# Operand waits of the score matmuls, the engine that makes the first head's low key part, and the order of vector work at the end of attention

A Trainium2 kernel in raw Bass, reviewed for correctness before it was run.

## The reference

~~~python
import numpy as np
import jax
import jax.numpy as jnp
def _softmax(x, axis=-1):
    return jax.nn.softmax(x, axis=axis)
def _gelu(x):
    return jax.nn.gelu(x, approximate=True)
def _silu(x):
    return jax.nn.silu(x)
def _sigmoid(x):
    return jax.nn.sigmoid(x)
def _layernorm(x, axis=-1, eps=1e-05):
    m = jnp.mean(x, axis=axis, keepdims=True)
    v = jnp.var(x, axis=axis, keepdims=True)
    return (x - m) / jnp.sqrt(v + eps)
def _scatter_add(tgt, idx, src, axis=0):
    return tgt.at[idx].add(src)
def _segment_sum(src, seg, n):
    return jax.ops.segment_sum(src, seg, n)
kernel_name = 'mk_xattn_ffn_d1_seqx_r2_40f416'
def setup_inputs(seed: int=0):
    np.random.seed(seed)
    _w = jnp.asarray
    def _rec_inputs():
        import jax
        import jax.numpy as jnp
        _rk = jax.random.key(seed)
        x = 7.22e-05 + 1 * jax.random.normal(jax.random.fold_in(_rk, 1), (4, 1024, 1024), jnp.float32)
        _lenS = 1024 - jax.random.randint(jax.random.fold_in(_rk, 7), (4,), 0, max(1, 1024 // 4) + 1, jnp.int32)
        _lenS2 = 1024 - jax.random.randint(jax.random.fold_in(_rk, 8), (4,), 0, max(1, 1024 // 4) + 1, jnp.int32)
        _ctx_2048P = jax.random.normal(jax.random.fold_in(_rk, 11), (4, 16, 1024), jnp.float32)
        _ctx_2048c = jax.random.dirichlet(jax.random.fold_in(_rk, 511), 0.3 * jnp.ones((16,), jnp.float32), (4, 1024))
        _ctx_2048t = jnp.einsum('bsk,bkd->bsd', _ctx_2048c, _ctx_2048P)
        _ctx_2048t = _ctx_2048t * jax.lax.rsqrt(jnp.mean(jnp.square(_ctx_2048t)) + 1e-12) * 0.953939
        ctx_2048 = 4.13588e-05 + 0.999923 * (_ctx_2048t + 0.3 * jax.random.normal(jax.random.fold_in(_rk, 611), (4, 1024, 1024), jnp.float32))
        return (x, ctx_2048)
    x, ctx_2048 = _rec_inputs()
    def _L0_xattn_setup():
        import jax, jax.numpy as jnp
        import numpy as np
        N_HEAD = 8
        key = jax.random.key(seed)
        k1, k2, k3 = jax.random.split(key, 3)
        B, D, L = (4, 512, 1024)
        q = jax.random.normal(k1, (B, D, L), dtype=jnp.float32)
        k = jax.random.normal(k2, (B, D, L), dtype=jnp.float32)
        v = jax.random.normal(k3, (B, D, L), dtype=jnp.float32)
        gamma = jnp.ones((), dtype=jnp.float32)
        return {'q': q, 'k': k, 'v': v, 'gamma': gamma}
    _L0_xattn_all = _L0_xattn_setup()
    _L0_xattn_in = {k: v for k, v in _L0_xattn_all.items() if k in ('gamma',)}
    del _L0_xattn_all
    def _L0_ffn_setup():
        import jax, jax.numpy as jnp
        import numpy as np
        B, S, D, K, R = (4, 1024, 1024, 8, 64)
        key = jax.random.key(seed)
        ks = jax.random.split(key, 7)
        x = jax.random.normal(ks[0], (B, S, D), dtype=jnp.float32)
        U = jax.random.normal(ks[1], (K, D, R), dtype=jnp.float32) * 0.02
        V = jax.random.normal(ks[2], (K, R, D), dtype=jnp.float32) * 0.02
        W1 = jax.random.normal(ks[3], (D, D), dtype=jnp.float32) * 0.02
        b1 = jnp.zeros((D,), dtype=jnp.float32)
        W2 = jax.random.normal(ks[4], (D, K), dtype=jnp.float32) * 0.02
        b2 = jnp.zeros((K,), dtype=jnp.float32)
        return {'x': x, 'U': U, 'V': V, 'W1': W1, 'b1': b1, 'W2': W2, 'b2': b2}
    _L0_ffn_all = _L0_ffn_setup()
    _L0_ffn_in = {k: v for k, v in _L0_ffn_all.items() if k in ('U', 'V', 'W1', 'b1', 'W2', 'b2')}
    del _L0_ffn_all
    return {'x': x, 'ctx_2048': ctx_2048, 'L0_xattn_gamma': _L0_xattn_in['gamma'], 'L0_ffn_U': _L0_ffn_in['U'], 'L0_ffn_V': _L0_ffn_in['V'], 'L0_ffn_W1': _L0_ffn_in['W1'], 'L0_ffn_b1': _L0_ffn_in['b1'], 'L0_ffn_W2': _L0_ffn_in['W2'], 'L0_ffn_b2': _L0_ffn_in['b2']}
def reference(x, ctx_2048, L0_xattn_gamma, L0_ffn_U, L0_ffn_V, L0_ffn_W1, L0_ffn_b1, L0_ffn_W2, L0_ffn_b2):
    import jax
    import jax.numpy as jnp
    def _L0_xattn_ref(q, k, v, gamma):
        import jax, jax.numpy as jnp
        import numpy as np
        N_HEAD = 8
        B, Dq, Lq = q.shape
        Dv, Lk = (v.shape[-2], v.shape[-1])
        h = N_HEAD
        dq = Dq // h
        dv = Dv // h
        qh = q.reshape(B, h, dq, Lq)
        kh = k.reshape(B, h, dq, Lk)
        vh = v.reshape(B, h, dv, Lk)
        scale = 1.0 / jnp.sqrt(jnp.asarray(dq, dtype=q.dtype))
        qk = jnp.einsum('bhdq,bhdl->bhql', qh, kh) * scale
        sm = jax.nn.softmax(qk, axis=-1)
        ret = jnp.einsum('bhql,bhdl->bhdq', sm, vh)
        ret = ret.reshape(B, Dv, Lq)
        return gamma * ret
    def _L0_ffn_ref(x, U, V, W1, b1, W2, b2):
        import jax, jax.numpy as jnp
        import numpy as np
        B, S, D, K, R = (4, 1024, 1024, 8, 64)
        h = jax.nn.relu(jnp.einsum('bsd,de->bse', x, W1) + b1)
        alpha = jax.nn.softmax(jnp.einsum('bse,ek->bsk', h, W2) + b2, axis=-1)
        vx = jnp.einsum('krd,bsd->bskr', V, x)
        uvx = jnp.einsum('kdr,bskr->bskd', U, vx)
        out = jnp.einsum('bsk,bskd->bsd', alpha, uvx)
        return out
    x = x + _L0_xattn_ref(_layernorm(x, axis=-1), ctx_2048, ctx_2048, L0_xattn_gamma)
    x = x + _L0_ffn_ref(_layernorm(x, axis=-1), L0_ffn_U, L0_ffn_V, L0_ffn_W1, L0_ffn_b1, L0_ffn_W2, L0_ffn_b2)
    return x
_drawn_inputs = setup_inputs
def setup_inputs(seed=0):
    import zlib
    import numpy as np
    out = dict(_drawn_inputs(seed))
    spreads = {'L0_ffn_b1': (0.0, 2.0), 'L0_ffn_b2': (0.0, 2.0)}
    factors = {'L0_ffn_W1': 7.582, 'L0_ffn_W2': 6.308}
    for name, (base, spread) in spreads.items():
        noise = np.random.default_rng([zlib.crc32(name.encode()), seed]).standard_normal(out[name].shape)
        drawn = base * np.exp(spread * noise) if base else spread * noise
        out[name] = jnp.asarray(drawn.astype(out[name].dtype))
    for name, factor in factors.items():
        out[name] = (out[name] * factor).astype(out[name].dtype)
    return out
~~~

## The kernel before

This version passed the check below.

Parts that the change does not touch are left out, as marked.

~~~python
from contextlib import ExitStack
import concourse.bass as bass
from concourse import mybir
F32 = mybir.dt.float32
F32R = mybir.dt.float32r
ALU = mybir.AluOpType
ACT = mybir.ActivationFunctionType
AX_X = mybir.AxisListType.X
P = 128
BANK = 512
FIRST = 4
EPS = 1e-5
class SbufMap:
    def __init__(self, nc, offset):
        self.nc, self.at = nc, offset
    def tensor(self, name, shape, dtype=F32):
        size = 4
        for n in shape[1:]:
            size *= n
        got = self.nc.alloc_sbuf_tensor_at(name, shape, dtype, offset=self.at)
        self.at += (size + 31) // 32 * 32
        assert self.at <= self.nc.sbuf_usable_end, name
        return got
def as_f32(tile):
    return tile.bitcast(F32)
def interleave(big, small, lead, rate):
# ... lines 27 to 35 left out
def attention(nc, sem, x, ctx, ctx_t, gamma, x1, scratch, shared):
    rows, L = x.shape
    heads = rows // P
    JB = L // P
    HALF = JB // 2
    assert L == 2 * BANK and HALF * P == BANK
    place = SbufMap(nc, shared["loaded_end"])
    pt_hi, pt_lo = [], []
    for b in range(2):
        pt_hi.append(place.tensor(f"pt_hi{b}", [P, JB, BANK], F32R))
        pt_lo.append(place.tensor(f"pt_lo{b}", [P, JB, BANK], F32R))
    assert place.at == shared["first_at"]
    q_hi, q_lo, k_hi, k_lo = ([place.tensor(f"{name}0", [P, L], F32R)] for name in ("q_hi", "q_lo", "k_hi", "k_lo"))
    for name, tiles in (("q_hi", q_hi), ("q_lo", q_lo), ("k_hi", k_hi), ("k_lo", k_lo)):
        tiles.append(place.tensor(f"{name}1", [P, L], F32R))
    assert place.at == shared["nt_at"] + 4 * L * 4
    x_raw = place.tensor("x_raw", [P, L])
    k_raw = place.tensor("k_raw", [P, L])
    v_raw = place.tensor("v_raw", [P, JB, P])
    q32 = place.tensor("q32", [P, L])
# ... lines 56 to 58 left out
    probs = [place.tensor(f"probs{b}", [P, L]) for b in range(2)]
    gain_row = [place.tensor(f"gain_row{b}", [P, BANK]) for b in range(2)]
    scaled = [place.tensor(f"scaled{b}", [P, BANK]) for b in range(2)]
    top = SbufMap(nc, shared["top_at"])
    x1_out = [top.tensor(f"x1_out{b}", [P, BANK]) for b in range(2)]
    first_mean_var = [place.tensor(f"first_mean_var{k}", [P, 2]) for k in range(FIRST)]
    first_var_eps = [place.tensor(f"first_var_eps{k}", [P, 1]) for k in range(FIRST)]
    first_rstd = [place.tensor(f"first_rstd{k}", [P, 1]) for k in range(FIRST)]
    gamma_col = place.tensor("gamma_col", [P, 1])
    stats = [place.tensor(f"stats{b}", [P, 12]) for b in range(2)]
# ... lines 69 to 76 left out
    ident, minus_half, zero_col = shared["ident"], shared["minus_half"], shared["zero_col"]
    scores, turned0, turned1, attended = shared["scores"], shared["turned0"], shared["turned1"], shared["attended"]
    first_turned = shared["turned"]
    s_gamma = sem("s_gamma")
    s_x_in, s_k_in, s_v_in, s_res_in = sem("s_x_in"), sem("s_k_in"), sem("s_v_in"), sem("s_res_in")
    s_pre = shared["s_pre"]
    s_stat, s_stats, s_var, s_qscale, s_q32 = (sem("s_stat"), sem("s_stats"), sem("s_var"), sem("s_qscale"),
                                               sem("s_q32"))
    s_qhi, s_qlo, s_ksplit, s_vsplit = sem("s_qhi"), sem("s_qlo"), sem("s_ksplit"), sem("s_vsplit")
    s_scores, s_max, s_exp = sem("s_scores"), sem("s_max"), sem("s_exp")
    s_turn0, s_turn1 = sem("s_turn0"), sem("s_turn1")
# ... lines 88 to 91 left out
    s_x1, s_const = shared["s_x1"], shared["s_const"]
    s_f_in = [sem(f"s_f_in{k}") for k in range(FIRST)]
    s_f_stat, s_f_stats, s_f_var, s_f_rstd = sem("s_f_stat"), sem("s_f_stats"), sem("s_f_var"), sem("s_f_rstd")
    s_f_n = [sem(f"s_f_n{k}") for k in range(FIRST)]
    s_turn, s_hi, s_lo = shared["s_turn"], shared["s_hi"], shared["s_lo"]
    s_w_first = shared["s_w_first"]
    first_n = shared["first_n"]
    def first_place(u):
        return slice(None), slice(u % 2 * 4, u % 2 * 4 + 4), slice(u // 2 * P, (u // 2 + 1) * P)
    def over_heads(eng, slot):
        slot(0, 0, 0, True, False)
        slot(1, JB, 1, False, False)
        with eng.Fori(1, heads // 2 - 1) as pair:
            slot(pair * 2, pair * (2 * JB), 0, False, False)
            slot(pair * 2 + 1, pair * (2 * JB) + JB, 1, False, False)
        slot(heads - 2, (heads - 2) * JB, 0, False, False)
        slot(heads - 1, (heads - 1) * JB, 1, False, True)
        return heads, heads * JB
    def sync(sp):
# ... lines 111 to 114 left out
        def load_k(h):
            sp.dma_start(k_raw[:], ctx[rows_of(h), :]).then_inc(s_k_in, 16)
        def load_v(h):
            sp.dma_start(v_raw[:], ctx_t[rows_of(h), :].rearrange("p (b d) -> p b d", d=P)).then_inc(s_v_in, 16)
# ... lines 119 to 127 left out
        def store_x1(h, b):
            sp.wait_ge(s_added, h * 2 + b + 1)
            sp.dma_start(x1[rows_of(h), b * BANK:(b + 1) * BANK], x1_out[b][:]).then_inc(s_x1[b], 16)
        def load_first(n):
            sp.wait_ge(s_scores, n)
            for b in range(2):
                sp.wait_ge(s_x1[b], 16 * len(first_n))
            for k, tile in enumerate(first_n):
                sp.dma_start(tile[:], x1[bass.ts(k, P), :]).then_inc(s_f_in[k], 16)
        def preload_weights(count):
# ... lines 138 to 141 left out
        def slot(h, n, parity, first, last):
# ... lines 143 to 155 left out
            if more:
                sp.wait_ge(s_ksplit, h * 2 + 4)
                load_k(h + 2)
                sp.wait_ge(s_q32, h + 2)
# ... lines 160 to 172 left out
        load_x(1)
        sp.wait_ge(s_ksplit, 2)
        load_k(1)
        h, _ = over_heads(sp, slot)
# ... lines 177 to 179 left out
    def gpsimd(pool):
        def scale_of_queries(h, b):
            pool.wait_ge(s_var, h + 1)
            nc.gpsimd.tensor_tensor(q_scale[b][:], var_scaled[b][:], minus_half[:], ALU.pow).then_inc(s_qscale, 1)
        def split_keys(h, n, b):
            pool.wait_ge(s_k_in, h * 16 + 16)
            if not (isinstance(h, int) and h < 2):
                pool.wait_ge(s_scores, n - JB)
            nc.gpsimd.tensor_tensor(k_hi[b][:], k_raw[:], zero_col[:].to_broadcast([P, L]), ALU.add).then_inc(s_ksplit, 1)
            pool.wait_ge(s_ksplit, h * 2 + 1)
            nc.gpsimd.tensor_tensor(k_lo[b][:], k_raw[:], as_f32(k_hi[b][:]), ALU.subtract).then_inc(s_ksplit, 1)
        def split_values(h, n, b):
            pool.wait_ge(s_v_in, h * 16 + 16)
            if not (isinstance(h, int) and h < 2):
                pool.wait_ge(s_pv, n - JB)
            nc.gpsimd.tensor_tensor(v_hi[b][:], v_raw[:], zero_col[:].unsqueeze(2).to_broadcast([P, JB, P]),
                                    ALU.add).then_inc(s_vsplit, 1)
            pool.wait_ge(s_vsplit, h * 2 + 1)
            nc.gpsimd.tensor_tensor(v_lo[b][:], v_raw[:], as_f32(v_hi[b][:]), ALU.subtract).then_inc(s_vsplit, 1)
        def low_queries(h, b):
            pool.wait_ge(s_qhi, h + 1)
            nc.gpsimd.tensor_tensor(q_lo[b][:], q32[:], as_f32(q_hi[b][:]), ALU.subtract).then_inc(s_qlo, 1)
        def add_residual(h, b):
            pool.wait_ge(s_scaled, h * 2 + b + 1)
            if b == 0:
                pool.wait_ge(s_res_in, h * 16 + 16)
            if not (isinstance(h, int) and h == 0):
                pool.wait_ge(s_x1[b], h * 16)
            nc.gpsimd.tensor_tensor(x1_out[b][:], x_res[:, b * BANK:(b + 1) * BANK], scaled[b][:],
                                    ALU.add).then_inc(s_added, 1)
        def first_factor(k):
            pool.wait_ge(s_f_var, k + 1)
            nc.gpsimd.tensor_tensor(first_rstd[k][:], first_var_eps[k][:], minus_half[:], ALU.pow).then_inc(s_f_rstd, 1)
        def normalise_first(k):
            pool.wait_ge(s_f_rstd, k + 1)
            nc.gpsimd.tensor_scalar(first_n[k][:], first_n[k][:], first_mean_var[k][:, 0:1], first_rstd[k][:],
                                    ALU.subtract, ALU.mult).then_inc(s_f_n[k], 1)
        def split_first_weights(n):
            raw, hi, lo = shared["first_weights"]
            pool.wait_ge(s_pre, 16 * len(shared["loads"]))
            pool.wait_ge(s_pv, n - 4)
            nc.gpsimd.tensor_tensor(hi, raw, zero_col[:].unsqueeze(2).to_broadcast([P, JB, P]), ALU.add).then_inc(s_w_first, 1)
            pool.wait_ge(s_w_first, 1)
            nc.gpsimd.tensor_tensor(lo, raw, as_f32(hi), ALU.subtract).then_inc(s_w_first, 1)
        def slot(h, n, parity, first, last):
            split_values(h, n, parity)
            if not first:
                add_residual(h - 1, 0)
            if last:
                first_factor(0)
                normalise_first(0)
                first_factor(1)
                first_factor(2)
            if not last:
                scale_of_queries(h + 1, 1 - parity)
                split_keys(h + 1, n + JB, 1 - parity)
                low_queries(h + 1, 1 - parity)
            if not first:
                add_residual(h - 1, 1)
        nc.gpsimd.memset(minus_half[:], -0.5).then_inc(s_const, 1)
        nc.gpsimd.memset(zero_col[:], 0.0).then_inc(s_const, 1)
        nc.gpsimd.memset(ident[:], 0.0).then_inc(s_const, 1)
        pool.wait_ge(s_const, 3)
        nc.gpsimd.affine_select(out=ident[:], in_=ident[:], compare_op=ALU.not_equal, fill=1.0, base=0,
                                pattern=[[-1, P]], channel_multiplier=1).then_inc(s_const, 1)
        scale_of_queries(0, 0)
        h, n = over_heads(pool, slot)
        first_factor(3)
        split_first_weights(n)
        add_residual(h - 1, 0)
        add_residual(h - 1, 1)
    def scalar(act):
        def high_probs(t, j, n, part, early):
            s_turn, s_hi = (s_turn0, s_hi0) if part == 0 else (s_turn1, s_hi1)
            half = j // HALF
            act.wait_ge(s_turn, t + 1)
            if j % HALF == 0 and not early:
                act.wait_ge(s_pv, n - JB + 4 * half + (2 if part == 0 else 4))
            src = turned0 if part == 0 else turned1[j % 2]
            col = j % HALF * P
            nc.scalar.activation(pt_hi[half][:, 4 * part:4 * part + 4, col:col + P], src[:],
                                 ACT.Copy).then_inc(s_hi, 1)
        def exps(s, j, b):
            act.wait_ge(s_max, s + 1)
            nc.scalar.activation(probs[j % 2][:], scores[j % 2][:], ACT.Exp, bias=neg_max[:, j:j + 1],
                                 accum_out=row_sum[b][:, j:j + 1]).then_inc(s_exp, 1)
        def high_queries(h, n, b):
            act.wait_ge(s_q32, h + 1)
            if not (isinstance(h, int) and h < 2):
                act.wait_ge(s_scores, n - JB)
            nc.scalar.activation(q_hi[b][:], q32[:], ACT.Copy).then_inc(s_qhi, 1)
        def slot(h, n, parity, first, last):
            for j in range(JB):
                back = (n + j - 1, (j - 1) % JB, n if j else n - JB)
                early = first or (j == 0 and isinstance(h, int) and h == 1)
                if not (first and j == 0):
                    high_probs(*back, 0, early)
                exps(n + j, j, parity)
                if not (first and j == 0):
                    high_probs(*back, 1, early)
                if j == 5 and not last:
                    high_queries(h + 1, n + JB, 1 - parity)
        act.wait_ge(s_k_in, 16)
        nc.scalar.activation(k_hi[0][:], k_raw[:], ACT.Copy).then_inc(s_ksplit, 1)
        high_queries(0, 0, 0)
        h, n = over_heads(act, slot)
        for part in range(2):
            high_probs(n - 1, JB - 1, n - JB, part, False)
        for u in range(2 * FIRST):
            act.wait_ge(s_turn, u + 1)
            nc.scalar.activation(shared["nt_hi"][first_place(u)], first_turned[u % 2], ACT.Copy).then_inc(s_hi, 1)
    def tensor(pe):
        mm = nc.tensor.matmul
        def score_products(s, j, h, b):
            if j == 0:
                pe.wait_ge(s_qlo, h + 1)
                pe.wait_ge(s_ksplit, h * 2 + 2)
            if not (isinstance(s, int) and s < 2):
                pe.wait_ge(s_exp, s - 1)
            qh, ql = q_hi[b][:, j * P:(j + 1) * P], q_lo[b][:, j * P:(j + 1) * P]
            for q, k, start, stop in ((qh, k_hi, True, False), (qh, k_lo, False, False), (ql, k_hi, False, True)):
                for c in range(2):
                    last = mm(scores[j % 2][:, c * BANK:(c + 1) * BANK], q, k[b][:, c * BANK:(c + 1) * BANK],
                              start=start, stop=stop)
            last.then_inc(s_scores, 1)
        def turns(t, j):
            def turn(i):
                if i == 0:
                    pe.wait_ge(s_exp, t + 1)
                    if not (isinstance(t, int) and t < 1):
                        pe.wait_ge(s_lo0, t)
                if i == 4 and not (isinstance(t, int) and t < 2):
                    pe.wait_ge(s_lo1, t - 1)
                dst = turned0 if i < 4 else turned1[j % 2]
                ins = pe.transpose(dst[:, i % 4, :], probs[j % 2][:, i * P:(i + 1) * P], ident[:])
                if i == 3:
                    ins.then_inc(s_turn0, 1)
                if i == 7:
                    ins.then_inc(s_turn1, 1)
            return [lambda i=i: turn(i) for i in range(JB)]
        def attended_products(h, n, half, quarter, b):
            def product(i):
                if i == 0 and quarter == 0:
                    pe.wait_ge(s_lo0, n + 4 * half + 4)
                    pe.wait_ge(s_lo1, n + 4 * half + 4)
                    if half == 0:
                        pe.wait_ge(s_vsplit, h * 2 + 2)
                    if not (isinstance(h, int) and h == 0 and half == 0):
                        pe.wait_ge(s_scaled, h * 2 + half)
                lb = 2 * quarter + i // 3
                v, pt = ((v_hi, pt_hi), (v_hi, pt_lo), (v_lo, pt_hi))[i % 3]
                ins = mm(attended[:], v[b][:, lb, :], pt[half][:, lb, :],
                         start=(quarter == 0 and i == 0), stop=(quarter == 3 and i == 5))
                if i == 5:
                    ins.then_inc(s_pv, 1)
            return [lambda i=i: product(i) for i in range(6)]
        def quarter_at(h, n, j, parity, first):
            if j >= 6:
                return attended_products(h, n, 0, j - 6, parity)
            if first:
                return []
            if j < 2:
                return attended_products(h - 1, n - JB, 0, j + 2, 1 - parity)
            return attended_products(h - 1, n - JB, 1, j - 2, 1 - parity)
        def turn_first(u):
            def turn(i):
                if i == 0:
                    pe.wait_ge(s_f_n[u // 2], 1)
                    if u == 0:
                        pe.wait_ge(s_exp, heads * JB)
                    elif u >= 2:
                        pe.wait_ge(s_lo, u - 1)
                block = u % 2 * 4 + i
# ... lines 353 to 364 left out
        for j in range(6):
            small = turns(n - 1, JB - 1) if j == 0 else turn_first(2 * j - 2) + turn_first(2 * j - 1) if j < 5 else []
            for issue in interleave(quarter_at(h, n, j, 0, False), small, 0, 2):
                issue()
    def vector(dve):
        def maxima(s, j):
            dve.wait_ge(s_scores, s + 1)
            nc.vector.tensor_reduce(neg_max[:, j:j + 1], scores[j % 2][:], AX_X, ALU.max,
                                    negate=True).then_inc(s_max, 1)
        def low_probs(t, j, part):
            s_hi, s_lo = (s_hi0, s_lo0) if part == 0 else (s_hi1, s_lo1)
            half, col = j // HALF, j % HALF * P
            dve.wait_ge(s_hi, t + 1)
            src = turned0 if part == 0 else turned1[j % 2]
            at = (slice(None), slice(4 * part, 4 * part + 4), slice(col, col + P))
            nc.vector.tensor_tensor(pt_lo[half][at], src[:], as_f32(pt_hi[half][at]),
                                    ALU.subtract).then_inc(s_lo, 1)
        def statistics(h, b, c):
            if c == 0:
                dve.wait_ge(s_x_in, h * 16 + 16)
            nc.vector.bn_stats(stats[b][:, 6 * c:6 * c + 6],
                               x_raw[:, c * BANK:(c + 1) * BANK]).then_inc(s_stat, 1)
        def variance(h, b):
            nc.vector.bn_aggr(mean_var[b][:], stats[b][:]).then_inc(s_stats, 1)
            dve.wait_ge(s_stats, h + 1)
            nc.vector.tensor_scalar(var_scaled[b][:], mean_var[b][:, 1:2], EPS, float(P),
                                    ALU.add, ALU.mult).then_inc(s_var, 1)
        def queries(h, b):
            dve.wait_ge(s_qscale, h + 1)
            if not (isinstance(h, int) and h == 0):
                dve.wait_ge(s_qlo, h)
            nc.vector.tensor_scalar(q32[:], x_raw[:], mean_var[b][:, 0:1], q_scale[b][:],
                                    ALU.subtract, ALU.mult).then_inc(s_q32, 1)
        def gains(h, half, b):
            number = h * 2 + half
# ... lines 400 to 407 left out
        def scale_attended(h, n, half):
            dve.wait_ge(s_pv, n + 4 * half + 4)
            dve.wait_ge(s_gain_in, h * 32 + (half * 16 + 16))
            if not (isinstance(h, int) and h == 0):
                dve.wait_ge(s_added, h * 2 + half - 1)
            nc.vector.tensor_tensor(scaled[half][:].rearrange("p (j a) -> p j a", j=HALF),
                                    attended[:].rearrange("p (j a) -> p j a", j=HALF),
                                    gain_row[half][:].rearrange("p (a j) -> p j a", j=HALF),
                                    ALU.mult).then_inc(s_scaled, 1)
        def first_statistics(part):
            k, c = part // 2, part % 2
            dve.wait_ge(s_f_in[k], 16)
            nc.vector.bn_stats(stats[k % 2][:, 6 * c:6 * c + 6],
                               first_n[k][:, c * BANK:(c + 1) * BANK]).then_inc(s_f_stat, 1)
        def first_variance(k):
            dve.wait_ge(s_f_stat, 2 * k + 2)
            nc.vector.bn_aggr(first_mean_var[k][:], stats[k % 2][:]).then_inc(s_f_stats, 1)
            dve.wait_ge(s_f_stats, k + 1)
            nc.vector.tensor_scalar(first_var_eps[k][:], first_mean_var[k][:, 1:2], EPS, None,
                                    ALU.add).then_inc(s_f_var, 1)
        def normalise_first(k):
            dve.wait_ge(s_f_rstd, k + 1)
            nc.vector.tensor_scalar(first_n[k][:], first_n[k][:], first_mean_var[k][:, 0:1], first_rstd[k][:],
                                    ALU.subtract, ALU.mult).then_inc(s_f_n[k], 1)
        def low_first(u):
            dve.wait_ge(s_hi, u + 1)
            at = first_place(u)
            nc.vector.tensor_tensor(shared["nt_lo"][at], first_turned[u % 2], as_f32(shared["nt_hi"][at]),
                                    ALU.subtract).then_inc(s_lo, 1)
        def slot(h, n, parity, first, last):
            for j in range(JB):
                s = n + j
                maxima(s, j)
                if j == 3 and not last:
                    dve.wait_ge(s_stat, h * 2 + 4)
                if not (first and j < 1):
                    low_probs(s - 1, (j - 1) % JB, 0)
                if not (first and j < 2):
                    low_probs(s - 2, (j - 2) % JB, 1)
                if j in (1, 5) and not first:
                    scale_attended(h - 1, n - JB, j // 4)
                if last and j > 0:
                    first_statistics(j - 1)
                    if j % 2 == 0:
                        first_variance(j // 2 - 1)
                    if j == 5:
                        normalise_first(1)
                if j in (0, 2) and not last:
                    statistics(h + 1, 1 - parity, j // 2)
                if j == 3 and not last:
                    variance(h + 1, 1 - parity)
                if j == 2 and not first:
                    gains(h - 1, 1, 1 - parity)
                if j == 4 and not last:
                    queries(h + 1, 1 - parity)
                if j == 6:
                    gains(h, 0, parity)
        statistics(0, 0, 0)
        statistics(0, 0, 1)
        dve.wait_ge(s_stat, 2)
        variance(0, 0)
        queries(0, 0)
        dve.wait_ge(s_ksplit, 1)
        nc.vector.tensor_tensor(k_lo[0][:], k_raw[:], as_f32(k_hi[0][:]), ALU.subtract).then_inc(s_ksplit, 1)
        dve.wait_ge(s_qhi, 1)
        nc.vector.tensor_tensor(q_lo[0][:], q32[:], as_f32(q_hi[0][:]), ALU.subtract).then_inc(s_qlo, 1)
        h, n = over_heads(dve, slot)
        low_probs(n - 1, JB - 1, 0)
        low_probs(n - 2, JB - 2, 1)
        low_probs(n - 1, JB - 1, 1)
        first_statistics(JB - 1)
        first_variance(3)
        gains(h - 1, 1, 1)
        scale_attended(h - 1, n - JB, 0)
        low_first(0)
        normalise_first(2)
        low_first(1)
        low_first(2)
        normalise_first(3)
        for u in range(3, 2 * FIRST):
            low_first(u)
        scale_attended(h - 1, n - JB, 1)
    return sync, gpsimd, scalar, tensor, vector
def mixture(nc, sem, x1, shared, out):
    rows, D = x1.shape
    tiles = rows // P
    GT = BANK // P
    groups = tiles // GT
    KB = D // P
    E = shared["w2_raw"].shape[2]
    KR = shared["v_hi"].shape[2]
    RB = KR // P
    assert D == 2 * BANK and KR == BANK and RB == 4 and GT == FIRST and KB == 2 * GT
    w1_raw, w1_hi, w1_lo = shared["w1_raw"], shared["w1_hi"], shared["w1_lo"]
    v_raw, v_hi, v_lo = shared["v_raw"], shared["v_hi"], shared["v_lo"]
    u_raw, u_hi, u_lo = shared["u_raw"], shared["u_hi"], shared["u_lo"]
    w2_both = shared["w2_both"]
    w2_raw, b1_col, b2_row = shared["w2_raw"], shared["b1_col"], shared["b2_row"]
    place = SbufMap(nc, shared["end"])
    x_in, normed = shared["first_n"][:2], shared["first_n"][2:]
    nt_hi, nt_lo = shared["nt_hi"], shared["nt_lo"]
    ht_hi = [place.tensor(f"ht_hi{b}", [P, BANK], F32R) for b in range(2)]
    low, after = SbufMap(nc, place.at), SbufMap(nc, place.at)
    hidden = [place.tensor(f"hidden{b}", [P, BANK]) for b in range(2)]
    ht_lo = [low.tensor(f"ht_lo{b}", [P, BANK], F32R) for b in range(2)]
    logits_t = after.tensor("logits_t", [2 * E, BANK])
    gated = [place.tensor(f"gated{b}", [P, KR]) for b in range(2)]
    gt_hi = [place.tensor(f"gt_hi{b}", [P, RB, P], F32R) for b in range(2)]
    gt_lo = [place.tensor(f"gt_lo{b}", [P, RB, P], F32R) for b in range(2)]
    top = SbufMap(nc, shared["top_at"])
    result = [top.tensor(f"result{b}", [P, BANK]) for b in range(4)]
    ident, minus_half = shared["ident"], shared["minus_half"]
    stats = place.tensor("stats2", [P, 12])
    mean_var = [place.tensor(f"mean_var2{k}", [P, 2]) for k in range(GT)]
    var_eps = [place.tensor(f"var_eps{k}", [P, 1]) for k in range(GT)]
    rstd = [place.tensor(f"rstd{k}", [P, 1]) for k in range(GT)]
    logit_part = place.tensor("logit_part", [P, GT, E])
    logits = place.tensor("logits", [P, GT, E])
    centred = place.tensor("centred", [P, GT, E])
    neg_max = place.tensor("neg_max2", [P, GT])
    e_logits = place.tensor("e_logits", [P, GT, E])
    e_sum = place.tensor("e_sum", [P, GT])
# ... lines 530 to 547 left out
    def over_groups(eng, slot):
        slot(0, True, False)
        with eng.Fori(1, groups - 1) as g:
            slot(g, False, False)
        slot(groups - 1, False, True)
    LEAD = 2 * GT
    def next_n(k):
        return [("n", k, 0), ("n", k, 1)]
    def units_of(last):
# ... lines 557 to 561 left out
        for stage, units in beside.items():
            numbered[stage] = [(number + i, *u) for i, u in enumerate(units)]
            number += len(units)
        return numbered
    UNITS = 3 * GT
    STATISTICS_AT = (1, 2, 4, 5)
    cols = [slice(e * P, (e + 1) * P) for e in range(KB)]
    chunks = [(w1_raw[:, :, c], w1_hi[:, :, c], w1_lo[:, :, c]) for c in cols]
    chunks += [(v_raw[:, k:k + 2, :], v_hi[:, k:k + 2, :], v_lo[:, k:k + 2, :]) for k in range(0, KB, 2)]
# ... lines 571 to 574 left out
    def sync(sp):
        def load(t, b):
            sp.dma_start(x_in[b][:], x1[bass.ts(t, P), :]).then_inc(s_xin[b], 16)
        def load_residual(g, i):
            b = i % 4
            if not (isinstance(g, int) and g == 0 and i < 4):
                sp.wait_ge(s_out[b], g * 32 + (i // 4) * 16)
            sp.dma_start(result[b][:], x1[bass.ts(g * GT + i // 2, P), i % 2 * BANK:(i % 2 + 1) * BANK]
                         ).then_inc(s_res[b], 16)
        def store(g, i):
            sp.wait_ge(s_yadd, g * (2 * GT) + (i + 1))
            sp.dma_start(out[bass.ts(g * GT + i // 2, P), i % 2 * BANK:(i % 2 + 1) * BANK],
                         result[i % 4][:]).then_inc(s_out[i % 4], 16)
        def slot(g, first, last):
# ... lines 589 to 609 left out
        for b in range(4):
            sp.wait_ge(s_out[b], groups * 32)
    def gpsimd(pool):
        def factor(g, k):
            pool.wait_ge(s_var, g * GT + (k + 1))
            nc.gpsimd.tensor_tensor(rstd[k][:], var_eps[k][:], minus_half[:], ALU.pow).then_inc(s_rstd, 1)
        def slot(g, first, last):
            if not last:
                for k in range(GT):
                    factor(g, k)
        over_groups(pool, slot)
    def scalar(act):
        def split_weights(n):
# ... lines 623 to 661 left out
    def tensor(pe):
        mm = nc.tensor.matmul
        def hidden_products(g, e):
            def product(k, i):
                if k == 0 and i == 0:
                    if e == 0:
                        pe.wait_ge(s_lo, g * UNITS + LEAD)
                    if isinstance(g, int) and g == 0 and e == 0:
                        pe.wait_ge(shared["s_w_first"], 2)
                    elif isinstance(g, int) and g == 0:
                        pe.wait_ge(s_wlo, e)
                    if e >= 2:
                        pe.wait_ge(s_relu, g * KB + (e - 1))
                    elif not (isinstance(g, int) and g == 0):
                        pe.wait_ge(s_gated, g * GT + (e - 1))
                w, n = ((w1_hi, nt_hi), (w1_lo, nt_hi), (w1_hi, nt_lo))[i]
                ins = mm(work[e % 2], w[:, k, cols[e]], n[:, k, :], start=(k == 0 and i == 0),
                         stop=(k == KB - 1 and i == 2))
                if k == KB - 1 and i == 2:
                    ins.then_inc(s_hidden, 1)
            return [lambda k=k, i=i: product(k, i) for k in range(KB) for i in range(3)]
        def router_products(g, e):
            def product(i):
                if i == 0:
                    pe.wait_ge(s_hlo, g * KB + (e + 1))
                    if e == 0 and isinstance(g, int) and g == 0:
                        pe.wait_ge(s_w2, 2)
                    elif e == 0:
                        pe.wait_ge(s_lt_out, g)
                    mm(lt_ps[0:2 * E, :], w2_both[:, e, :], ht_hi[e % 2][:], start=(e == 0),
                       stop=(e == KB - 1), skip_group_check=True)
                else:
                    mm(lt_ps[0:E, :], w2_both[:, e, 0:E], ht_lo[e % 2][:], start=False,
                       stop=(e == KB - 1), skip_group_check=True).then_inc(s_route, 1)
            return [lambda i=i: product(i) for i in range(2)]
        def turn_logits(g):
# ... lines 698 to 703 left out
        def value_products(g, k):
            def product(d, i):
# ... lines 706 to 712 left out
                n, w = ((nt_hi, v_hi), (nt_hi, v_lo), (nt_lo, v_hi))[i]
                ins = mm(work[k % 2], n[:, d, k * P:(k + 1) * P], w[:, d, :], start=(d == 0 and i == 0),
                         stop=(d == KB - 1 and i == 2))
                if d == KB - 1 and i == 2:
                    ins.then_inc(s_v, 1)
            return [lambda d=d, i=i: product(d, i) for d in range(KB) for i in range(3)]
        def expert_products(g, k, unit):
            def product(c, r, i):
# ... lines 721 to 727 left out
                w, u = ((gt_hi, u_hi), (gt_hi, u_lo), (gt_lo, u_hi))[i]
                ins = mm(y_ps[c], w[k % 2][:, r, :], u[:, r, c * BANK:(c + 1) * BANK],
                         start=(r == 0 and i == 0), stop=(r == RB - 1 and i == 2))
                if r == RB - 1 and i == 2:
# ... lines 732 to 772 left out
    def vector(dve):
        def statistics(g, k):
            b = k % 2
            dve.wait_ge(s_xin[b], g * 32 + (k // 2 * 16 + 16))
            for c in range(2):
                nc.vector.bn_stats(stats[:, 6 * c:6 * c + 6],
                                   x_in[b][:, c * BANK:(c + 1) * BANK]).then_inc(s_stat, 1)
        def variance(g, k):
            nc.vector.bn_aggr(mean_var[k][:], stats[:]).then_inc(s_stats, 1)
            dve.wait_ge(s_stats, g * GT + (k + 1))
            nc.vector.tensor_scalar(var_eps[k][:], mean_var[k][:, 1:2], EPS, None, ALU.add).then_inc(s_var, 1)
        def normalise(g, k, turned_units):
# ... lines 785 to 787 left out
            nc.vector.tensor_scalar(normed[k % 2][:], x_in[k % 2][:], mean_var[k][:, 0:1], rstd[k][:],
                                    ALU.subtract, ALU.mult).then_inc(s_normed, 1)
        def low_hidden(g, e):
            dve.wait_ge(s_hhi, g * KB + (e + 1))
            nc.vector.tensor_tensor(ht_lo[e % 2][:], hidden[e % 2][:], as_f32(ht_hi[e % 2][:]),
                                    ALU.subtract).then_inc(s_hlo, 1)
        def low_unit(g, number, what, k, c):
            dve.wait_ge(s_hi, g * UNITS + (LEAD + number + 1))
            at = (slice(None), slice(4 * c, 4 * c + 4), slice(k * P, (k + 1) * P))
            hi, lo = (nt_hi[at], nt_lo[at]) if what == "n" else (gt_hi[k % 2][:], gt_lo[k % 2][:])
            nc.vector.tensor_tensor(lo, turned[number % 2], as_f32(hi), ALU.subtract).then_inc(s_lo, 1)
        def split_weights(n):
            raw, hi, lo = chunks[n]
            dve.wait_ge(s_whi, n)
            nc.vector.tensor_tensor(lo, raw, as_f32(hi), ALU.subtract).then_inc(s_wlo, 1)
        def softmax(g):
            dve.wait_ge(s_l, g + 1)
# ... lines 805 to 808 left out
            dve.wait_ge(s_logits, g + 1)
            nc.vector.tensor_reduce(neg_max[:], logits[:], AX_X, ALU.max, negate=True).then_inc(s_negmax, 1)
            dve.wait_ge(s_negmax, g + 1)
            nc.vector.tensor_tensor(centred[:], logits[:], neg_max[:].unsqueeze(2).to_broadcast([P, GT, E]),
# ... lines 813 to 872 left out
        dve.wait_ge(s_w2, 1)
        nc.vector.tensor_tensor(w2_both[:, :, E:2 * E], w2_raw[:], as_f32(w2_both[:, :, 0:E]),
                                ALU.subtract).then_inc(s_w2, 1)
        over_groups(dve, slot)
    return sync, gpsimd, scalar, tensor, vector
def cross_attention_and_mixture(nc, x, ctx, ctx_t, gamma, u_t, v_t, w1, b1_t, w2, b2, out):
    D, KR = v_t.shape
    E = w2.shape[1]
    KB, RB = D // P, KR // P
    x1 = nc.dram_tensor("x1", tuple(x.shape), F32, kind="Internal").ap()
    scratch = nc.dram_tensor("gains", (2 * x.shape[0] // P, BANK), F32, kind="Internal").ap()
# ... lines 884 to 903 left out
    shared["first_at"] = place.at
    shared["first_n"] = [place.tensor(f"first_n{k}", [P, D]) for k in range(FIRST)]
    shared["nt_at"] = place.at
    shared["nt_hi"] = place.tensor("nt_hi", [P, KB, BANK], F32R)
    shared["nt_lo"] = place.tensor("nt_lo", [P, KB, BANK], F32R)
    shared["u_hi"] = place.tensor("u_hi", [P, RB, D], F32R)
# ... lines 910 to 920 left out
    with ExitStack() as stack:
        def sem(name):
            return stack.enter_context(nc.semaphore(name))
        def psum(name, shape):
            return stack.enter_context(nc.psum_tensor(name, shape, F32))
# ... lines 926 to 944 left out
        @block.gpsimd
        def _(pool):
            for _, gpsimd, *_ in parts:
                gpsimd(pool)
# ... lines 949 to 960 left out
def kernel(**inputs):
# ... lines 962 to 966 left out
    B, S, D = x.shape
    heads = B * S // P
    U, V = np.asarray(inputs["L0_ffn_U"]), np.asarray(inputs["L0_ffn_V"])
# ... lines 970 to 985 left out
    args = [nc.dram_tensor(name, a.shape, mybir.dt.from_np(a.dtype), kind="ExternalInput").ap()
            for name, a in arrays.items()]
    args.append(nc.dram_tensor("out", (B * S, D), F32, kind="ExternalOutput").ap())
# ... lines 989 to 992 left out
~~~

## The change

The change shortens the start of each head and the hand-over from attention to the mixture. The score matmuls wait for each operand part only when they first need it, so the high-by-high products can start before the low parts exist. The first head's `k_lo` moves to GpSimd, so it runs beside the vector engine's work on the queries. The last statistics of the fourth first-group tile move into the last slot, and the first low split of the turned tiles is issued earlier in the tail.

~~~diff
--- before.py
+++ after.py
@@ -242,8 +242,10 @@
         pool.wait_ge(s_const, 3)
         nc.gpsimd.affine_select(out=ident[:], in_=ident[:], compare_op=ALU.not_equal, fill=1.0, base=0,
                                 pattern=[[-1, P]], channel_multiplier=1).then_inc(s_const, 1)
         scale_of_queries(0, 0)
+        pool.wait_ge(s_ksplit, 1)
+        nc.gpsimd.tensor_tensor(k_lo[0][:], k_raw[:], as_f32(k_hi[0][:]), ALU.subtract).then_inc(s_ksplit, 1)
         h, n = over_heads(pool, slot)
         first_factor(3)
         split_first_weights(n)
         add_residual(h - 1, 0)
@@ -290,18 +292,22 @@
             nc.scalar.activation(shared["nt_hi"][first_place(u)], first_turned[u % 2], ACT.Copy).then_inc(s_hi, 1)
     def tensor(pe):
         mm = nc.tensor.matmul
         def score_products(s, j, h, b):
-            if j == 0:
-                pe.wait_ge(s_qlo, h + 1)
-                pe.wait_ge(s_ksplit, h * 2 + 2)
             if not (isinstance(s, int) and s < 2):
                 pe.wait_ge(s_exp, s - 1)
-            qh, ql = q_hi[b][:, j * P:(j + 1) * P], q_lo[b][:, j * P:(j + 1) * P]
-            for q, k, start, stop in ((qh, k_hi, True, False), (qh, k_lo, False, False), (ql, k_hi, False, True)):
+            queries = slice(j * P, (j + 1) * P)
+            for i, (q, k) in enumerate(((q_hi, k_hi), (q_hi, k_lo), (q_lo, k_hi))):
+                if j == 0 and i == 0:
+                    pe.wait_ge(s_qhi, h + 1)
+                    pe.wait_ge(s_ksplit, h * 2 + 1)
+                elif j == 0 and i == 1:
+                    pe.wait_ge(s_ksplit, h * 2 + 2)
+                elif j == 0:
+                    pe.wait_ge(s_qlo, h + 1)
                 for c in range(2):
-                    last = mm(scores[j % 2][:, c * BANK:(c + 1) * BANK], q, k[b][:, c * BANK:(c + 1) * BANK],
-                              start=start, stop=stop)
+                    last = mm(scores[j % 2][:, c * BANK:(c + 1) * BANK], q[b][:, queries],
+                              k[b][:, c * BANK:(c + 1) * BANK], start=(i == 0), stop=(i == 2))
             last.then_inc(s_scores, 1)
         def turns(t, j):
             def turn(i):
                 if i == 0:
@@ -451,8 +457,11 @@
                     if j % 2 == 0:
                         first_variance(j // 2 - 1)
                     if j == 5:
                         normalise_first(1)
+                    if j == 7:
+                        first_statistics(JB - 1)
+                        first_variance(FIRST - 1)
                 if j in (0, 2) and not last:
                     statistics(h + 1, 1 - parity, j // 2)
                 if j == 3 and not last:
                     variance(h + 1, 1 - parity)
@@ -466,23 +475,19 @@
         statistics(0, 0, 1)
         dve.wait_ge(s_stat, 2)
         variance(0, 0)
         queries(0, 0)
-        dve.wait_ge(s_ksplit, 1)
-        nc.vector.tensor_tensor(k_lo[0][:], k_raw[:], as_f32(k_hi[0][:]), ALU.subtract).then_inc(s_ksplit, 1)
         dve.wait_ge(s_qhi, 1)
         nc.vector.tensor_tensor(q_lo[0][:], q32[:], as_f32(q_hi[0][:]), ALU.subtract).then_inc(s_qlo, 1)
         h, n = over_heads(dve, slot)
         low_probs(n - 1, JB - 1, 0)
         low_probs(n - 2, JB - 2, 1)
         low_probs(n - 1, JB - 1, 1)
-        first_statistics(JB - 1)
-        first_variance(3)
+        low_first(0)
         gains(h - 1, 1, 1)
         scale_attended(h - 1, n - JB, 0)
-        low_first(0)
+        low_first(1)
         normalise_first(2)
-        low_first(1)
         low_first(2)
         normalise_first(3)
         for u in range(3, 2 * FIRST):
             low_first(u)
~~~

## The check

The check is the build for the chip, then a run in the instruction-level simulator with its race detector on. The run must end, and the outputs must be finite and agree with the reference within bounds. The ways it can end:

A. it passes
B. a data race: two accesses to the same memory (SBUF, PSUM or DRAM) that nothing orders, a PSUM bank conflict among them
C. a semaphore race: a wait that different increments can meet, or an increment or clear that is not ordered with a wait and can change what the wait sees
D. deadlock or hang: instructions wait on each other for ever, whether the build finds the cycle, the simulator stops, or the run times out
E. NaN or inf turns up in an output or on the way
F. wrong values: finite, but they differ from the reference by more than the check allows
G. a read of memory that was never written or still holds another tile's data, or an access out of bounds
H. the build refuses the kernel: no space, an operand or instruction that the hardware rules do not allow, or a check of the builder such as low-precision accumulation
I. the chip stops the program with an error

## The review, before the run

Sizes used: 4096 rows give `heads` = 32, `JB` = 8, and n = 256 after the last slot.

**Score operands.** At j == 0 the PE now waits `s_qhi >= h+1` and `s_ksplit >= 2h+1` before q_hi·k_hi. It waits `s_ksplit >= 2h+2` before k_lo, and `s_qlo >= h+1` before q_lo. Each part is covered before its first read, and j > 0 inherits the waits. The old `s_qlo` wait already implied `s_qhi`, so no new condition can block. `s_scores` still rises after all six matmuls, so every reuse guard on q, k and raw buffers keeps its meaning.

**Score banks.** Matmuls start earlier, but `s_exp >= s-1` still comes first, and that exp itself waited on `s_max`. Start, stop and accumulation order are unchanged, so numerics are too.

**`s_ksplit`.** Act raises it to 1. GpSimd waits for 1 and raises it to 2. GpSimd's k_hi for head 1 (to 3) needs `s_k_in >= 32`, so it needs `load_k(1)`, which waits `s_ksplit >= 2`. Increments from the two engines are therefore ordered.

**`k_raw`.** Act and GpSimd both read it before value 2, and the next load waits for 2. GpSimd's wait on act's increment also covers the DMA, since act waited `s_k_in >= 16`. The next write of `k_lo[0]` is for head 2, behind `s_scores >= 8`.

**GpSimd start.** `scale_of_queries(0, 0)` precedes the new wait, so q32, q_hi and q_lo of head 0 do not depend on it. Act's k_hi is act's first instruction. `split_values(0)` comes after the increment to 2, so a value load queued behind `load_k(1)` cannot close a cycle.

**Statistics in the last slot.** At j == 7 the existing `first_statistics(6)` already waits `s_f_in[3]`, so part 7 adds no DMA wait. `first_variance(3)` waits `s_f_stat >= 8`, and eight parts have been issued by then. `stats[1]` was last read by `first_variance(1)` at j == 4, whose `s_f_stats` was waited on. `s_f_var` still rises in order 1 to 4.

**Tail order, the place that deserves the least trust.** `low_first(0)` now stands before `gains` and `scale_attended(h-1, n-JB, 0)`.
- It waits `s_hi >= 1`, then act's `s_turn >= 1`, then `turn_first(0)` in PE tail step j = 1.
- That turn needs `s_f_n[0]` and `s_exp >= 256`. Step j = 0 before it needs `s_lo0 >= 255` and `s_lo1 >= 254`, both issued in the last slot at j = 7.
- None of this needs the new gains or `s_scaled`. The `s_scaled >= 63` wait belongs to PE step j = 2, where `turn_first(2)` also waits `s_lo >= 1`.
- `scale_attended(0)` then needs `s_pv >= 252`, finished at step j = 1. `turn_first(0)` and `turn_first(1)` have no `s_lo` wait.
- `low_first(1)` needs `turn_first(1)`, also step j = 1. `normalise_first(2)` needs `s_f_rstd >= 3`, issued by GpSimd in its last slot. It precedes `low_first(2)`, and `turn_first(4)` waits explicitly for `s_f_n[2]`.
- `normalise_first(3)` needs `first_factor(3)`, whose `s_f_var >= 4` now arrives earlier. No cycle.

**Aliases of the earlier write.** From the placement asserts, `nt_lo` blocks 0 to 3 lie over `x_raw` and `k_raw`, and blocks 4 to 7 over `v_raw` and `q32`. `x_raw` is read by the vector engine itself, and its last read raises `s_q32`, which act awaited before the `s_hi` that `low_first(0)` awaits. GpSimd's last `k_raw` read raises `s_ksplit`, which the PE awaited before the last head's k_lo product, hence before `turn_first(0)`. `q32` is covered through `s_qlo` and `v_raw` through `s_vsplit`. `nt_hi` over the odd q/k buffers is guarded by `s_exp >= 256`.

**PSUM in the tail.** A turn with u >= 2 waits `s_lo >= u-1`, and the calls of `low_first` stay in order 0 to 7.

**Uninitialised reads, shapes, dtypes.** The GpSimd subtract has the same form as in `split_keys`. No buffer or semaphore is new.

The omitted lines (sync slot, gains body, interleave) are unchanged and carry a little risk.

A 93%, B 2%, C 1%, D 2%, E 0%, F 1%, G 0%, H 1%, I 0%.

Forecast: A

## The result

The version passed the check.

## Which parts matter

Each of these was run through the same check:

- the change without its part at lines 246 to 246 (from `h, n = over_heads(pool, slot)`) of the kernel before: deadlocked ("DeadlockException: Deadlock detected! / simulate(): machine quiescent with 67 timeline(s) still parked — deadlock: /   core 0 I-1576: parked on DeviceAcquire { device: Engine { engine: PE, component: WAIT_STAGE }, role: OTHER, parts: DeviceParts { mask: 65535, mode: 0 } }")
- the change without its part at lines 294 to 303 (from `if j == 0:`) of the kernel before: passed the check
- the change without its part at lines 470 to 471 (from `dve.wait_ge(s_ksplit, 1)`) of the kernel before: failed with a data race ("RaceCondition: Single-core race (core 0) / WRITE(k_lo0_78) without proper synchronization with prior op WRITE(k_lo0_78) which is DVE instruction #6, but this WRITE is only synchronized with DVE instructions through #4. / Prior Instruction I-4475 : DVE TensorTensor wait:S[s_ksplit]>=1 out=[dt.float32r@k_lo0_78_set:[[1024, 128], [1, 1024]]] in=[dt.float32@k_raw_84_set:[[1024, 128], [1, 1024]], dt.float32@k_hi0_77_set:[[1024, 128], [1, 1024]]] op=AluOpType.subtract  update:S[s_ksplit]++1")

## Why

**First head's `k_lo`.** The first three `s_ksplit` counts have one producer each.
- Act raises it to 1 with `nc.scalar.activation(k_hi[0][:], k_raw[:], ACT.Copy).then_inc(s_ksplit, 1)`.
- GpSimd waits for 1 with `pool.wait_ge(s_ksplit, 1)` and raises it to 2 with the moved subtract.
- The next increment is in `split_keys(1)`, which waits `s_k_in >= 32`. That needs `load_k(1)`, which stands after `sp.wait_ge(s_ksplit, 2)`.

So `k_raw` is not loaded again before both readers are done, and no count can be met by the wrong increment. Two runs show that the two halves of this move belong together.

*The vector subtract kept as well.* The run failed with a race on `k_lo0_78`. Both engines wait only for count 1 and then write the same buffer. The message says the later write is "only synchronized with DVE instructions through #4", and the earlier write is #6. Counted from 1 over the vector engine's operations, #1 and #2 are the two `bn_stats`, #3 `bn_aggr`, #4 the `tensor_scalar` that raises `s_var`, #5 `q32`, and #6 the `k_lo` subtract. GpSimd's last sync with the vector engine at that point is the `s_var` wait in `scale_of_queries(0, 0)`. That fits the new GpSimd subtract as the later writer, though the printed text does not name it.

*The GpSimd subtract left out.* The run deadlocked. In code order, SP's `sp.wait_ge(s_ksplit, 2)` comes before `load_k(1)`. GpSimd's `pool.wait_ge(s_k_in, h * 16 + 16)` in `split_keys(1)` comes before its own increment. With no producer for count 2, SP waits for GpSimd's increment, and that increment stands behind a wait for SP's load. PE's wait for `h * 2 + 2` at head 0 cannot be met either. The message shows a parked PE instruction without naming its wait.

**Score waits.** Each operand is awaited before its first use: `s_qhi` and `h * 2 + 1` before q_hi·k_hi, `h * 2 + 2` before k_lo, `s_qlo` before q_lo. The run with the old form of this part also passed, so the split is not needed for correctness. Waiting for `h * 2 + 1` before the k_lo product would have left that read unordered (not run).

**Fourth tile's statistics.** At j == 7 part 7 follows part 6, which already waits for `s_f_in[3]`. `first_variance(3)` waits `s_f_stat >= 8`, and eight parts have been issued. `stats[1]` was last read by `first_variance(1)` at j == 4, and the `s_f_stats` wait that follows this read in the same call stands before part 6.

**Vector tail.** `low_first(0)` and `low_first(1)` need `turn_first(0)` and `turn_first(1)`, both in PE tail step j = 1. `scale_attended(h - 1, n - JB, 0)` raises `s_scaled` to 63, and PE first waits for 63 in step j = 2. The first two low splits may therefore stand around that call. `turn_first(2)` is issued in step j = 2, together with the product that waits for 63. Had `low_first(2)` gone before the call, the vector engine could have waited for a turn that PE holds behind that wait (not run; the order inside the step depends on `interleave`).

**Aliases.** By the placement asserts `low_first(0)` writes over `x_raw` and `k_raw`. The last `k_raw` read raises `s_ksplit` to 64, which PE awaited before the last head's k_lo product, ahead of `turn_first(0)`.

The evidence leaves two things open: no run isolates the statistics move or the tail order, and no run shows a time.

## On a chip

The pass does not show that the moved subtract or the earlier matmuls save time on a chip; the Trainium skill's page "SBUF — State Buffer" says that a vector instruction with two SBUF inputs contends with a GpSimd instruction that reads SBUF, so the two low splits of head 0 may block one another. Nothing shown compares the GpSimd and vector results for this float32r subtract bit by bit on a chip.

## The review in hindsight

The forecast was right. The deciding step was the `s_ksplit` count: "Act raises it to 1. GpSimd waits for 1 and raises it to 2", with `load_k(1)` tied to the value 2. The two failing runs bear on exactly this count: with no producer of count 2 the kernel stops, and with two producers the writes to `k_lo[0]` race.

The review named the tail order as the place that deserves the least trust and closed it with the `s_hi`, `s_turn`, `s_lo` and `s_scaled` chain. The pass agrees with that, but no run with a part left out tests the tail, so the reasoning there rests on the code alone. The review also took the score waits as adding no blocking condition, since the old `s_qlo` wait implied `s_qhi`. The passing run with the old waits fits that. No real flaw shows.

## What to carry to other kernels

When an operation moves from one engine to another, check that the removal and the insertion both happened, and count the semaphore it raises: a missing producer stopped this kernel, and a doubled one raced on the buffer. Follow that count to the load that refills the source buffer, because here the load, the next split and the matmuls all hang on it. When one wait at the top is split into several, check that each operand's wait stands before its first read.
